# A change to a kernel

A Trainium2 kernel in raw Bass. Each change is traced through the code before it is run; then its result is given, and at the end why.

## The inputs

From the reference program:

~~~python
kernel_name = 'mk_recurrent_d2_jaxref_r8_ff32b2'
~~~

The reference program's inputs, by name, type and shape:

~~~text
L0_attn_x: float32 [2, 1024, 128]
L0_attn_q_w1: float32 [128, 512]
L0_attn_q_b1: float32 [512]
L0_attn_q_w2: float32 [512, 128]
L0_attn_q_b2: float32 [128]
L0_attn_k_w1: float32 [128, 512]
L0_attn_k_b1: float32 [512]
L0_attn_k_w2: float32 [512, 128]
L0_attn_k_b2: float32 [128]
L0_attn_v_w1: float32 [128, 512]
L0_attn_v_b1: float32 [512]
L0_attn_v_w2: float32 [512, 128]
L0_attn_v_b2: float32 [128]
L0_attn_proj_w: float32 [128, 128]
L0_attn_proj_b: float32 [128]
L0_ffn_weight: float32 [128, 128]
L0_ffn_ln_gamma: float32 [128]
L0_ffn_ln_beta: float32 [128]
L1_attn_Wq: float32 [128, 1024]
L1_attn_Wk: float32 [128, 1024]
L1_attn_Wv: float32 [128, 1024]
L1_attn_W_pre_th: float32 [16, 16]
L1_attn_W_post_th: float32 [16, 16]
L1_attn_mem_k: float32 [16, 4, 64]
L1_attn_mem_v: float32 [16, 4, 64]
L1_attn_head_scale_params: float32 [1, 16, 1, 1]
L1_attn_Wg: float32 [128, 1024]
L1_attn_bg: float32 [1024]
L1_attn_Wo: float32 [1024, 128]
L1_ffn_gate_w: float32 [8, 128]
L1_ffn_down_w: float32 [8, 64, 128]
L1_ffn_down_b: float32 [8, 64]
L1_ffn_up_w: float32 [8, 128, 64]
L1_ffn_up_b: float32 [8, 128]
~~~

## The kernel

This version passes the check below. Parts that the changes do not touch are left out, as marked.

~~~python
from contextlib import ExitStack
import concourse.bass as bass
from concourse import mybir
ALU = mybir.AluOpType
ACT = mybir.ActivationFunctionType
F32 = mybir.dt.float32
BF16 = mybir.dt.bfloat16
I32 = mybir.dt.int32
AX_X = mybir.AxisListType.X
RMAX = bass.bass_isa.ReduceOp.max
RADD = bass.bass_isa.ReduceOp.add
P = 128
# ... lines 13 to 15 left out
def program(nc, A, out, debug=None):
    B, N, D = A["L0_attn_x"].shape
    HID = A["L0_attn_q_w1"].shape[1]
    HT = HID // P
    H = A["L1_attn_W_pre_th"].shape[0]
    DH0 = D // H
    HW = A["L1_attn_Wq"].shape[1]
    DH1 = HW // H
    MEM = A["L1_attn_mem_k"].shape[1]
    E, BN, _ = A["L1_ffn_down_w"].shape
    NT = N // P
    T = B * NT
    PAIRS = H // 2
    IL = P // H
    SPLITS = 3
    KR = SPLITS * SPLITS * DH0
    KW = MEM + N
    TOPK = 64
    with ExitStack() as top:
        def sb(name, shape, dt=F32, ctx=top, side="left"):
            return ctx.enter_context(nc.sbuf_tensor(name, shape, dt, side=side))
        def ps(name, shape, ctx, dt=F32):
            return ctx.enter_context(nc.psum_tensor(name, shape, dt))
        def sem(name, ctx=top):
# ... lines 40 to 46 left out
        kron_pre = sb("kron_pre", [P, H, IL])
        kron_post = sb("kron_post", [P, H, IL])
# ... lines 49 to 52 left out
        g0_dram = nc.dram_tensor("g0_dram", [P, T, D], F32, kind="Internal").ap()
        with ExitStack() as ctx:
            x_all = sb("x_all", [P, T, D], ctx=ctx)
            xnT_all = sb("xnT_all", [P, T * P], ctx=ctx)
            g0_all = sb("g0_all", [P, T, D], ctx=ctx)
            wq8 = sb("wq8", [P, D], ctx=ctx)
            fw = sb("fw", [P, D], ctx=ctx)
            lng = sb("lng", [P, D], ctx=ctx)
            lnb = sb("lnb", [P, D], ctx=ctx)
            wpre = sb("wpre", [P, H], ctx=ctx)
            wpost = sb("wpost", [P, H], ctx=ctx)
# ... lines 64 to 69 left out
            xn = sb("xn", [P, T, D], ctx=ctx)
            xq = sb("xq", [P, T, D], ctx=ctx)
            scratch = sb("scratch", [P, T, D], ctx=ctx)
# ... lines 73 to 157 left out
            def _(dve):
# ... lines 159 to 192 left out
                for src, kron in ((wpre, kron_pre), (wpost, kron_post)):
                    link(nc.vector.tensor_tensor(kron[:], src[:].unsqueeze(2).to_broadcast([P, H, IL]),
                                                 d8[:].unsqueeze(1).to_broadcast([P, H, IL]), ALU.mult))
# ... lines 196 to 198 left out
                    ins = nc.vector.tensor_scalar(xn[:, t, :], x_all[:, t, :], mv[:, t, 0:1], rstd[:, 0, t:t + 1],
                                                  ALU.subtract, ALU.mult)
                    if t % 4 == 3:
                        ins.then_inc(xn_ready, 1)
                dve.wait_ge(xn_ready, T // 4)
                for t in range(T):
                    ins = nc.vector.bn_stats(stats2[:, t, :], xn[:, t, :])
                link(ins)
                for t in range(T):
                    ins = nc.vector.bn_aggr(mv2[:, t, :], stats2[:, t, :])
                link(ins)
                nc.vector.tensor_scalar_add(mv2[:, :, 1], mv2[:, :, 1], 1e-3).then_inc(var_ready, 1)
                dve.wait_ge(std_ready, 2)
                link(nc.vector.reciprocal(rstd[:, 1, :], std[:, 1, :]))
                for t in range(T):
                    ins = nc.vector.tensor_scalar(xq[:, t, :], xn[:, t, :], mv2[:, t, 0:1], rstd[:, 1, t:t + 1],
                                                  ALU.subtract, ALU.mult)
                link(ins)
                link(nc.vector.tensor_tensor(xq[:], xq[:], lng[:].unsqueeze(1).to_broadcast([P, T, D]), ALU.mult))
                nc.vector.tensor_tensor(xq[:], xq[:], lnb[:].unsqueeze(1).to_broadcast([P, T, D]),
                                        ALU.add).then_inc(xn2_ready, 1)
                dve.wait_ge(abs_ready, 1)
                nc.vector.reduce_max(amax[:], scratch[:].rearrange("p t d -> p (t d)"), AX_X).then_inc(sums_ready, 1)
                dve.wait_ge(reduced, 1)
                link(nc.vector.tensor_scalar(cols[:, 0:1], gsum[:], 1.0 / (D * D), None, ALU.mult))
                link(nc.vector.tensor_scalar(cols[:, 1:2], cols[:, 0:1], 1e-5, None, ALU.add))
                link(nc.vector.reciprocal(cols[:, 2:3], cols[:, 1:2]))
                link(nc.vector.tensor_scalar(wq8[:], fw[:], cols[:, 2:3], ROUND, ALU.mult, ALU.add))
                link(nc.vector.tensor_scalar(wq8[:], wq8[:], ROUND, 1.0, ALU.subtract, ALU.min))
                link(nc.vector.tensor_scalar(wq8[:], wq8[:], -1.0, None, ALU.max))
                dve.wait_ge(reduced, 2)
                link(nc.vector.reciprocal(cols[:, 3:4], gmax[:]))
                link(nc.vector.tensor_scalar(cols[:, 3:4], cols[:, 3:4], QB, None, ALU.mult))
                link(nc.vector.tensor_scalar(xq[:], xq[:], cols[:, 3:4], QB - 1e-5, ALU.mult, ALU.min))
                nc.vector.tensor_scalar(xq[:], xq[:], -QB + 1e-5, None, ALU.max).then_inc(xq_ready, 1)
                link(nc.vector.tensor_tensor(cols[:, 4:5], gmax[:], cols[:, 0:1], ALU.mult))
                nc.vector.tensor_scalar(cols[:, 4:5], cols[:, 4:5], 1.0 / QB, None, ALU.mult).then_inc(wq_ready, 1)
            @block.tensor
            def _(pe):
                pe.wait_ge(consts, 2)
                for q in range(T // 4):
                    pe.wait_ge(xn_ready, q + 1)
                    for t in range(4 * q, 4 * q + 4):
                        mm = nc.tensor.transpose(ps_t[:, q, (t % 4) * P:(t % 4 + 1) * P], xn[:, t, :], ident[:])
                    mm.then_inc(turned, 1)
                pe.wait_ge(xq_ready, 1)
                for q in range(T // 4):
                    pe.wait_ge(xnT_done, q + 1)
                    for t in range(4 * q, 4 * q + 4):
                        mm = nc.tensor.transpose(ps_t[:, q, (t % 4) * P:(t % 4 + 1) * P], xq[:, t, :], ident[:])
                    mm.then_inc(turned, 1)
                pe.wait_ge(wq_ready, 1)
                for q in range(T // 4):
                    pe.wait_ge(xqT_done, q + 1)
                    for t in range(4 * q, 4 * q + 4):
                        mm = nc.tensor.matmul(ps_y[:, q, (t % 4) * P:(t % 4 + 1) * P], xqT[:, t * P:(t + 1) * P],
                                              wq8[:], start=True, stop=True)
                    mm.then_inc(y_ready, 1)
        qk_parts = nc.dram_tensor("qk_parts", [2, SPLITS, P, N], BF16, kind="Internal").ap()
        def at_least(eng, s, value):
            if not isinstance(value, int) or value > 0:
                eng.wait_ge(s, value)
        def fresh(ctx, *names):
            sems = [sem(n, ctx) for n in names]
            with nc.Block() as reset:
                @reset.gpsimd
                def _(pool):
                    for s in sems:
                        pool.sem_clear(s)
            return sems
        with nc.Fori(0, B) as batch, ExitStack() as per_batch:
            tokens = ExitStack()
            xnT = sb("xnT", [P, KW], ctx=tokens, side="right")
            first_layer = ExitStack()
            ao = sb("ao", [P, NT, D], ctx=first_layer)
            with ExitStack() as layer0:
                va = sb("va", [P, NT, H, DH0 + 1], ctx=layer0)
                qsp = sb("qsp", [KR + 2, H, N], BF16, ctx=layer0)
                ksp = sb("ksp", [KR + 2, H, N], BF16, ctx=layer0)
                with ExitStack() as ctx:
                    xnT0 = sb("xnT0", [P, N], ctx=ctx)
                    w1 = [sb(f"{m}_w1", [P, HID], ctx=ctx) for m in "qkv"]
                    w2 = [sb(f"{m}_w2", [P, HT, D], ctx=ctx) for m in "qkv"]
                    b1 = sb("b1", [P, 3, HT], ctx=ctx)
                    b2 = sb("b2", [P, 2], ctx=ctx)
                    b2v = sb("b2v", [P, D], ctx=ctx)
                    hid = sb("hid", [P, 2, HT, 512], ctx=ctx)
                    rest = sb("rest", [P, 3, 512], ctx=ctx)
                    parts = sb("parts", [P, 2, SPLITS, N], BF16, ctx=ctx)
                    ps_h = ps("ps_h", [P, HT, 512], ctx)
                    ps_o = ps("ps_o", [P, 2, 512], ctx)
                    (q_in, k_in, v_in, ones_set, hid_ready, gelu_done, out_ready, out_read, parts_stored, spread_in,
                     step) = fresh(ctx, "q_in", "k_in", "v_in", "ones_set", "hid_ready", "gelu_done", "out_ready", "out_read",
                                   "parts_stored", "spread_in", "mlp_step")
                    there = (q_in, k_in, v_in)
                    LOADS = (5, 4, 4)
                    STEPS = [(m, c) for m in range(3) for c in range(N // 512)]
                    SCALE = float(DH0) ** -0.5
                    with nc.Block() as block:
                        @block.sync
                        def _(sp):
                            sp.dma_start(xnT0[:], xnT_dram[:, bass.ds(batch * N, N)]).then_inc(q_in, 16)
                            with nc.allow_non_contiguous_dma("biases, one value a partition"):
                                for m, name in enumerate("qkv"):
                                    sp.dma_start(w1[m][:], A[f"L0_attn_{name}_w1"]).then_inc(there[m], 16)
                                    sp.dma_start(b1[:, m, :], A[f"L0_attn_{name}_b1"].rearrange("(i p) -> p i", p=P)
                                                 ).then_inc(there[m], 16)
                                    sp.dma_start(w2[m][:], A[f"L0_attn_{name}_w2"].rearrange("(i p) d -> p i d", p=P)
# ... lines 307 to 328 stand in the diff
                            pool.wait_ge(ones_set, 1)
                            nc.gpsimd.memset(ksp[KR - DH0:KR + 2], 1.0).then_inc(ones_set, 1)
                        @block.tensor
                        def _(pe):
                            for s in range(len(STEPS) + 1):
                                if s < len(STEPS):
                                    m, c = STEPS[s]
                                    if c == 0:
                                        pe.wait_ge(there[m], 16 * LOADS[m])
                                    for i in range(HT):
                                        if s >= 1:
                                            pe.wait_ge(gelu_done, HT * (s - 1) + i + 1)
                                        nc.tensor.matmul(ps_h[:, i, :], w1[m][:, i * P:(i + 1) * P],
                                                         xnT0[:, c * 512:(c + 1) * 512],
                                                         start=True, stop=True).then_inc(hid_ready, 1)
                                if s >= 1:
                                    m, c = STEPS[s - 1]
                                    pe.wait_ge(gelu_done, HT * s)
                                    if s >= 3:
                                        pe.wait_ge(out_read, s - 2)
                                    o = ps_o[:, (s - 1) % 2, :]
# ... lines 350 to 356 stand in the diff
                                            for i in range(HT):
                                                mm = nc.tensor.matmul(o[:, t * P:(t + 1) * P], h[:, i, t * P:(t + 1) * P],
                                                                      w2[m][:, i, :], start=(i == 0), stop=(i == HT - 1))
                                    mm.then_inc(out_ready, 1)
                        @block.scalar
                        def _(act):
                            for s, (m, c) in enumerate(STEPS):
                                if s >= 2:
                                    act.wait_ge(out_ready, s - 1)
                                for i in range(HT):
                                    act.wait_ge(hid_ready, HT * s + i + 1)
                                    nc.scalar.activation(hid[:, s % 2, i, :], ps_h[:, i, :], ACT.Gelu,
                                                         bias=b1[:, m, i:i + 1]).then_inc(gelu_done, 1)
                        @block.vector
                        def _(dve):
                            n = [0]
                            def link(ins):
                                n[0] += 1
                                ins.then_inc(step, 1)
                                dve.wait_ge(step, n[0])
                            for s, (m, c) in enumerate(STEPS):
                                dve.wait_ge(out_ready, s + 1)
                                o = ps_o[:, s % 2, :]
                                if m < 2:
                                    link(nc.vector.tensor_scalar(rest[:, 0], o, b2[:, m:m + 1], (SCALE, 1.0)[m],
                                                                 ALU.add, ALU.mult))
                                    for j in range(SPLITS):
                                        part = parts[:, m, j, c * 512:(c + 1) * 512]
                                        ins = nc.vector.tensor_copy(part, rest[:, j])
                                        if j < SPLITS - 1:
                                            link(ins)
                                            link(nc.vector.tensor_tensor(rest[:, j + 1], rest[:, j], part, ALU.subtract))
                                    ins.then_inc(out_read, 1)
                                else:
                                    nc.vector.tensor_tensor(
                                        va[:, 4 * c:4 * c + 4, :, 0:DH0], o.rearrange("p (t h d) -> p t h d", t=4, d=DH0),
                                        b2v[:].rearrange("p (h d) -> p h d", d=DH0).unsqueeze(1)
                                        .to_broadcast([P, 4, H, DH0]), ALU.add).then_inc(out_read, 1)
                with ExitStack() as ctx:
                    va_cur = sb("va_cur", [P, NT, 32], ctx=ctx)
                    pt = sb("pt", [P, NT, 512], ctx=ctx)
                    mx = sb("mx", [P, NT], ctx=ctx)
                    nm = sb("nm", [NT, 2, P], BF16, ctx=ctx)
                    nm32 = sb("nm32", [NT, P], ctx=ctx)
                    ot_sb = sb("ot_sb", [P, 512], ctx=ctx)
                    rec = sb("rec", [P, 4], ctx=ctx)
                    sm = ps("sm", [P, 2, N], ctx)
                    st = ps("st", [P, 2, 512], ctx)
                    ot = ps("ot", [P, 512], ctx)
                    misc = ps("misc", [P, 512], ctx)
                    (sm_ready, sm_free, st_ready, st_free, maxes_ready, turn_ready, misc_free, negmax_part, negmax_ready, negmax_in,
                     va_ready, pv_ready, ot_copied, nat_ready, rec_ready, zeroed, gate) = fresh(
                        ctx, "sm_ready", "sm_free", "st_ready", "st_free", "maxes_ready", "turn_ready", "misc_free",
                        "negmax_part", "negmax_ready", "negmax_in", "va_ready", "pv_ready", "ot_copied", "nat_ready",
                        "rec_ready", "zeroed", "gate")
                    QC = N // 512
                    HALF = NT // 2
                    with nc.Block() as block:
                        @block.sync
                        def _(sp):
                            def negmax(h):
                                sp.wait_ge(negmax_ready, h + 1)
                                for r in range(2):
                                    sp.dma_start(qsp[KR + r:KR + r + 1, bass.ds(h, 1), :]
                                                 .rearrange("r o (t q) -> r (o t) q", q=P),
                                                 nm[:, r]).then_inc(negmax_in, 16)
                            negmax(0)
                            with sp.Fori(0, H - 1) as h:
                                negmax(h + 1)
                        @block.gpsimd
                        def _(pool):
                            nc.gpsimd.memset(va_cur[:], 0.0).then_inc(zeroed, 1)
                            pool.wait_ge(zeroed, 1)
                            with pool.Fori(0, H) as h:
                                pool.wait_ge(pv_ready, h * (2 * QC))
                                pool.sem_inc(gate, 1)
                                nc.gpsimd.tensor_copy(va_cur[:, :, 0:DH0 + 1],
                                                      va[:, :, bass.ds(h, 1), :]).then_inc(va_ready, 1)
                        @block.tensor
                        def _(pe):
# ... lines 437 to 465 left out
                            def natural(h, qc, use):
                                pe.wait_ge(ot_copied, h * QC + qc + 1)
                                pe.wait_ge(misc_free, use)
                                for j in range(4):
                                    mm = nc.tensor.matmul(misc[:, 16 * j:16 * j + DH0 + 1], ot_sb[:, j * P:(j + 1) * P],
                                                          d32[:, 0:DH0 + 1], start=True, stop=True)
# ... lines 472 to 500 left out
                            with pe.Fori(1, H - 2) as h:
                                head(h, False, 1, 1)
                            head(H - 2, False, 1, 0)
                            head(H - 1, False, 0, 0)
                            weigh(H - 1, 1, 1)
                            natural(H - 1, 1, 3 * H)
                        @block.scalar
                        def _(act):
# ... lines 509 to 520 left out
                            with act.Fori(1, H * QC) as u:
                                exps(u, False)
                            copy_sums(H * QC - 1)
                        @block.vector
                        def _(dve):
# ... lines 526 to 545 left out
                            def normalise(h, qc):
                                dve.wait_ge(nat_ready, h * QC + qc + 1)
                                m = misc[:, 0:64].rearrange("p (j c) -> p j c", c=16)
                                nc.vector.reciprocal(rec[:], m[:, :, DH0]).then_inc(rec_ready, 1)
                                dve.wait_ge(rec_ready, h * QC + qc + 1)
                                nc.vector.tensor_tensor(ao[:, 4 * qc:4 * qc + 4, bass.ds(h * DH0, DH0)], m[:, :, 0:DH0],
                                                        rec[:].unsqueeze(2).to_broadcast([P, 4, DH0]),
# ... lines 553 to 580 left out
                            with dve.Fori(1, H - 2) as h:
                                head(h, False, 1, 1)
                            head(H - 2, False, 1, 0)
                            head(H - 1, False, 0, 0)
                            normalise(H - 1, 1)
            with ExitStack() as ctx:
                xb = sb("xb", [P, NT, D], ctx=ctx)
                g1 = sb("g1", [P, NT, D], ctx=ctx)
                xb_dram = nc.dram_tensor("xb_dram", [P, NT, D], F32, kind="Internal").ap()
                g1_dram = nc.dram_tensor("g1_dram", [P, NT, D], F32, kind="Internal").ap()
                pw = sb("pw", [P, D], ctx=ctx)
                pb = sb("pb", [P, D], ctx=ctx)
                g0 = sb("g0", [P, NT, D], ctx=ctx)
                gwT = sb("gwT", [P, E], ctx=ctx)
                dw = sb("dw", [P, HT, D], ctx=ctx)
                uw = sb("uw", [P, E, BN], ctx=ctx)
                db = sb("db", [P, HT], ctx=ctx)
                ub = sb("ub", [E, D], ctx=ctx)
                aoT = sb("aoT", [P, N], ctx=ctx)
                dwT = sb("dwT", [P, HT, P], ctx=ctx)
                uwT = sb("uwT", [P, HT, D], ctx=ctx)
                hg = sb("hg", [P, HT, N], ctx=ctx)
                xn = sb("xn1", [P, NT, D], ctx=ctx)
# ... lines 604 to 609 left out
                wcol = sb("wcol", [P, HT], ctx=ctx)
# ... lines 611 to 616 left out
                (in_p, turned, copied, proj_ready, dsteps, std_in, std_out, xn_ready, pooled_ready, logits_ready,
                 route_exp, route_in, route_ready, bcast_ready, wcol_ready, hid_ready, hid_done, f_ready, f_done,
                 idx_ready, zeros_set, xb_ready, kept_out) = fresh(
# ... lines 620 to 623 left out
                with nc.Block() as block:
                    @block.sync
                    def _(sp):
                        with nc.allow_non_contiguous_dma("small weights"):
                            for dst, src in (
# ... lines 629 to 639 left out
                                sp.dma_start(dst, src).then_inc(in_p, 16)
# ... lines 641 to 653 left out
                    def _(pe):
# ... lines 655 to 665 left out
                        for q, w in enumerate((dw[:], uw[:].rearrange("p e c -> p (e c)")
                                               .rearrange("p (m c) -> p m c", c=P))):
                            for m in range(HT):
# ... lines 669 to 678 left out
                        for c in range(2):
                            for m in range(HT):
                                k = c * HT + m
                                if k >= 2:
                                    pe.wait_ge(hid_done, k - 1)
                                nc.tensor.matmul(pf[:, k % 2, :], dwT[:, m, :], xnT[:, MEM + c * 512:MEM + (c + 1) * 512],
                                                 start=True, stop=True).then_inc(hid_ready, 1)
# ... lines 686 to 690 left out
                        pe.wait_ge(hid_done, 2 * HT)
                        for q in range(2):
                            for t in range(4 * q, 4 * q + 4):
                                o = pf[:, q, (t % 4) * P:(t % 4 + 1) * P]
                                for m in range(HT):
# ... lines 696 to 700 left out
                    def _(act):
# ... lines 702 to 704 left out
                        for q, dst in enumerate((dwT, uwT)):
                            act.wait_ge(turned, q + 3)
                            nc.scalar.copy(dst[:], pa[:, q, :]).then_inc(copied, 1)
# ... lines 708 to 715 left out
                        for c in range(2):
                            for m in range(HT):
                                k = c * HT + m
                                act.wait_ge(hid_ready, k + 1)
# ... lines 720 to 725 left out
                    def _(dve):
# ... lines 727 to 732 left out
                        for q in range(2):
                            dve.wait_ge(proj_ready, q + 1)
                            half = slice(4 * q, 4 * q + 4)
                            link(nc.vector.tensor_tensor(xn[:, half, :], pp[:, q, :].rearrange("p (t d) -> p t d", d=D),
                                                         pb[:].unsqueeze(1).to_broadcast([P, 4, D]), ALU.add))
# ... lines 738 to 756 left out
                        nc.vector.tensor_scalar(pooled[:], pooled[:], 1.0 / N, None, ALU.mult).then_inc(pooled_ready, 1)
# ... lines 758 to 797 left out
                        link(nc.vector.tensor_tensor(uwT[:], uwT[:], wcol[:].unsqueeze(2).to_broadcast([P, HT, D]),
# ... lines 799 to 802 left out
            VB = 1 + (N - DH1 + P - 1) // P
            vn = sb("vn", [P, VB, HW], ctx=per_batch)
            rows_of = [MEM + DH1] + [min(P, N - DH1 - P * k) for k in range(VB - 1)]
# ... lines 806 to 808 left out
            qT = sb("qT", [P, N // GR, PAIRS, GR], ctx=query_scope)
            qT_dram = nc.dram_tensor("qT_dram", [P, N // GR, PAIRS, GR], F32, kind="Internal").ap()
            dots_dram = nc.dram_tensor("dots_dram", [N // (4 * IL), H, 4 * IL, KW], F32, kind="Internal").ap()
            tokens_dram = nc.dram_tensor("tokens_dram", [P, N], F32, kind="Internal").ap()
            at_dram = nc.dram_tensor("at_dram", [P, PAIRS * N], F32, kind="Internal").ap()
            with ExitStack() as ctx:
                w3 = [sb(f"w3_{m}", [P, HW], ctx=ctx) for m in "qkv"]
                sq = sb("sq", [P, 2, 512], ctx=ctx)
                nr = sb("nr", [H, 2, 512], ctx=ctx)
# ... lines 818 to 820 left out
                pick = sb("pick", [P, PAIRS, H], ctx=ctx)
                spread = sb("spread", [H, PAIRS, P], ctx=ctx)
# ... lines 823 to 826 left out
                (in_q, in_k, in_v, in_m, picks_set, q_ready, sq_ready, copied, sums_done, root_ready, inv_ready, spread_done,
                 scaled, msq, msum, mroot, steps, v_ready, v_done, mem_in) = fresh(
# ... lines 829 to 831 left out
                UNITS = [(w, c, r) for w in range(2) for c in range(N // 512) for r in range(PAIRS)]
# ... lines 833 to 844 left out
                with nc.Block() as block:
                    @block.sync
                    def _(sp):
                        for w, name, there in ((0, "L1_attn_Wq", in_q), (1, "L1_attn_Wk", in_k), (2, "L1_attn_Wv", in_v)):
                            sp.dma_start(w3[w][:], A[name]).then_inc(there, 16)
# ... lines 850 to 864 left out
                    def _(pool):
# ... lines 866 to 868 left out
                        for half in range(2):
                            nc.gpsimd.memset(flat[half * DH1:(half + 1) * DH1, half:PAIRS * H:H + 2], 1.0
                                             ).then_inc(picks_set, 1)
                            pool.wait_ge(picks_set, 2 + half)
                        nc.gpsimd.tensor_copy(spread[:].rearrange("h r (two d) -> h (r two) d", d=DH1),
                                              ident[0:H, 0:H].unsqueeze(2).to_broadcast([H, H, DH1])
                                              ).then_inc(picks_set, 1)
                    @block.tensor
                    def _(pe):
                        for u in range(U + LAG):
# ... lines 879 to 896 left out
                            if 1 <= u <= U:
# ... lines 898 to 903 left out
                                nc.tensor.matmul(pn[0:H, g % 2, :], pick[:, r, :], sq[:, (u - 1) % 2, :],
# ... lines 905 to 917 left out
                    def _(act):
                        for u in range(U + LAG):
# ... lines 920 to 928 left out
                            if 0 < u <= U and u % PAIRS == 0:
# ... lines 930 to 933 left out
                                nc.scalar.activation(nr[:, g % 2, :], pn[0:H, g % 2, :], ACT.Sqrt
# ... lines 935 to 973 left out
            G = N // DH1
# ... lines 975 to 984 left out
            def copies_of(s):
                whole = [k for k, rows in key_blocks(s) if rows == P]
                part = [[k] for k, rows in key_blocks(s) if rows != P]
# ... lines 988 to 995 left out
            PR = N // (2 * IL)
            PS = PR // G
            GR = 4 * IL
            GROUPS = N // GR
# ... lines 1000 to 1032 left out
            with ExitStack() as ctx:
# ... lines 1034 to 1066 left out
                (slot0, slot1, q_in0, q_in1, in0, in1, in2, qk_ready, staged, mixed, xs_ready, sampled, start_ready,
                 moved0, moved1, moved2, moved3, seen0, seen1, seen2, seen3, seen4, left_ready, pool_step, ex_ready, ex_zero, step,
                 masked, p_ready, turned, at_ready, out_saved, outside_ready, outside_sum) = fresh(
# ... lines 1070 to 1075 left out
                q_in = (q_in0, q_in1)
                dots_in = (in0, in1, in2)
                moved = (moved0, moved1, moved2, moved3)
                with nc.Block() as block:
                    @block.sync
                    def _(sp):
                        def fetch(g):
# ... lines 1083 to 1085 left out
                            sp.dma_start(qg[:, g % 2], qT_dram[:, g]).then_inc(q_in[g % 2], 16)
# ... lines 1087 to 1103 left out
                        def deliver(s):
                            sp.wait_ge(at_ready, copies_to((s + 1) * UT))
                            sp.dma_start(at_dram.rearrange("p (r n) -> p r n", n=N)
                                         [:, :, s * DH1:(s + 1) * DH1], ostage[:]).then_inc(out_saved, 16)
                        with nc.allow_non_contiguous_dma("queries of a group, rows of a unit"):
# ... lines 1109 to 1219 left out
                    def _(pe):
                        def scores(g, half, k):
                            n = tiles_to(g, half, k)
                            c0, c1 = keys_of(g)[k]
                            if half == 0 and k == 0:
                                pe.wait_ge(q_in[g % 2], 16 * (g // 2 + 1))
# ... lines 1226 to 1252 left out
                        def back(p, j, first, end):
# ... lines 1254 to 1259 left out
                            for n, ks in list(enumerate(copies_of(s)))[first:end]:
                                b = (at + n) % 2
                                at_least(pe, at_ready, at + n - 1)
                                for m, kb in enumerate(ks):
                                    rows = dict(key_blocks(s))[kb]
                                    mm = nc.tensor.matmul(pc[0:rows, b, m * P:(m + 1) * P],
                                                          ex[:, p % 2, j, first_of[kb]:first_of[kb] + rows], mix[:, j, :],
                                                          start=True, stop=True)
                                mm.then_inc(turned, 1)
                        def weigh(s):
# ... lines 1270 to 1272 left out
                            for r in range(PAIRS):
                                for k, rows in blocks:
                                    for half in range(2):
                                        h = 2 * r + half
                                        mm = nc.tensor.matmul(
                                            pc[half * DH1:(half + 1) * DH1, at % 2, r * DH1:(r + 1) * DH1],
                                            vn[0:rows, k, h * DH1:(h + 1) * DH1],
                                            aT[0:rows, k, :, h * IL:(h + 1) * IL],
# ... lines 1281 to 1308 left out
                    def _(act):
# ... lines 1310 to 1355 left out
                        def back(p, j, first, end):
# ... lines 1357 to 1360 left out
                            for n, ks in list(enumerate(copies_of(p // PS)))[first:end]:
                                b = (at + n) % 2
                                rows = dict(key_blocks(p // PS))[ks[0]]
                                act.wait_ge(turned, at + n + 1)
                                nc.scalar.copy(aT[0:rows, ks[0]:ks[-1] + 1, t % UT, :],
                                               pc[0:rows, b, 0:len(ks) * P].rearrange("p (k c) -> p k c", c=P)
# ... lines 1367 to 1403 left out
                    def _(dve):
                        n = [0]
                        def do(ins):
                            n[0] += 1
                            return ins.then_inc(step, 1)
                        def done(back=0):
                            at_least(dve, step, n[0] - back)
# ... lines 1411 to 1447 left out
                        def rounds(src, count):
                            for r in range(count):
                                for j in range(2):
                                    done(1)
                                    do(nc.vector.max(top[:, j, r, :], src[j] if r == 0 else wk[:, j, 0:src[j].shape[1]]))
                                if r < count - 1:
                                    for j in range(2):
                                        done(1)
                                        to = wk[:, j, 0:src[j].shape[1]]
                                        do(nc.vector.match_replace(to, top[:, j, r, :], src[j] if r == 0 else to, -BIG))
# ... lines 1458 to 1471 left out
                        def choose(p):
                            for r in range(PICK1 // 8):
                                for j in range(2):
                                    done(1 if r else 0)
                                    src = seg[:, j].rearrange("p s e -> p (s e)") if r == 0 else seg2[:, j]
                                    do(nc.vector.max(top[:, j, r, :], src))
                                if r == 0:
                                    do(nc.vector.tensor_reduce(lowest[:, p, :], seg[:, :, :, 7], AX_X, ALU.max))
                                if r < PICK1 // 8 - 1:
                                    for j in range(2):
                                        done(1)
                                        src = seg[:, j].rearrange("p s e -> p (s e)") if r == 0 else seg2[:, j]
                                        do(nc.vector.match_replace(seg2[:, j], top[:, j, r, :], src, -BIG))
# ... lines 1485 to 1529 left out
                        do(nc.vector.tensor_tensor(hits.rearrange("p (u e) -> p u e", e=PICK1),
                                                   left[:, first:PR, :].rearrange("p a b -> p (a b)").unsqueeze(2)
                                                   .to_broadcast([P, many, PICK1]),
                                                   ranks1[:].unsqueeze(1).to_broadcast([P, many, PICK1]), ALU.is_equal))
# ... lines 1534 to 1552 left out
            with ExitStack() as ctx:
                qT = sb("again_qT", [P, PAIRS, N], ctx=ctx)
# ... lines 1555 to 1567 left out
                (qs_zero, qs_ready, qk_ready, dots_ready, mixed, xs_ready, negmax, ex_ready, step, p_ready, turned,
                 at_ready, av_ready, av_done, gate, gate_act, restored, redone) = fresh(
# ... lines 1570 to 1572 left out
                with nc.Block() as block:
# ... lines 1574 to 1584 left out
                    def _(pool):
                        with pool.If(again > 0):
# ... lines 1587 to 1589 left out
                            def stage(s, i, j):
# ... lines 1591 to 1601 left out
                                for p2 in range(2):
                                    for half in range(2):
                                        part = slice(half * DH1, (half + 1) * DH1)
# ... lines 1605 to 1621 left out
                    def _(pe):
                        with pe.If(again > 0):
# ... lines 1624 to 1646 left out
                            def back(s, i, j):
# ... lines 1648 to 1650 left out
                                for n, ks in enumerate(copies_of(s)):
                                    b = (j * k + n) % 2
                                    at_least(pe, at_ready, at + n - 1)
                                    for m, kb in enumerate(ks):
                                        rows = dict(key_blocks(s))[kb]
                                        mm = nc.tensor.matmul(pc[0:rows, b, m * P:(m + 1) * P],
                                                              ex[:, j, first_of[kb]:first_of[kb] + rows], mix[:, j, :],
                                                              start=True, stop=True)
                                    mm.then_inc(turned, 1)
                            def weigh(s):
# ... lines 1661 to 1663 left out
                                for r in range(PAIRS):
                                    for k, rows in blocks:
                                        for half in range(2):
                                            h = 2 * r + half
                                            mm = nc.tensor.matmul(
                                                po[half * DH1:(half + 1) * DH1, r, :], vn[0:rows, k, h * DH1:(h + 1) * DH1],
                                                aT[0:rows, k, :, h * IL:(h + 1) * IL],
# ... lines 1671 to 1693 left out
                    def _(act):
                        with act.If(again > 0):
                            def front(s, i, j):
# ... lines 1697 to 1699 left out
                                for n, (c0, c1) in enumerate(pieces(s)):
# ... lines 1701 to 1710 left out
                                    dst = xs[:, q, j, c0:c1] if const else xs[:, bass.ds(q, 1), j, c0:c1]
                                    nc.scalar.copy(dst, pb[:, b, 0:c1 - c0]).then_inc(xs_ready, 1)
                            def exps(s, i):
                                for j in range(2):
# ... lines 1715 to 1726 left out
                                    src = xs[:, q, j, 0:width[s]] if const else xs[:, bass.ds(q, 1), j, 0:width[s]]
                                    nc.scalar.activation(ex[:, j, 0:width[s]], src, ACT.Exp,
                                                         bias=sc[:, j, 0:1]).then_inc(ex_ready, 1)
                            def back(s, i, j):
# ... lines 1731 to 1733 left out
                                for n, ks in enumerate(copies_of(s)):
                                    b = (j * k + n) % 2
                                    rows = dict(key_blocks(s))[ks[0]]
# ... lines 1737 to 1740 left out
                                    src = pc[0:rows, b, 0:len(ks) * P]
                                    dst = (aT[0:rows, ks[0]:ks[-1] + 1, at_u, :])
                                    nc.scalar.copy(dst, src.rearrange("p (k c) -> p k c", c=P)).then_inc(at_ready, 1)
# ... lines 1744 to 1768 left out
                    def _(dve):
                        with dve.If(again > 0):
                            CHAIN = 2 * (1 + 8 + 7 + 2)
                            def pair(s, i, parity):
                                n = [parity * CHAIN]
                                w = width[s]
                                def do(ins):
                                    n[0] += 1
                                    return ins.then_inc(step, 1)
# ... lines 1778 to 1786 left out
                                for r in range(8):
                                    for j in range(2):
                                        dve.wait_ge(step, n[0] - 1)
                                        do(nc.vector.max(top64[:, j, r, :], x[j] if r == 0 else u[j]))
                                    if r == 0:
                                        for j in range(2):
                                            dve.wait_ge(step, n[0] - 1 + j)
# ... lines 1794 to 1797 left out
                                    for j in range(2):
                                        dve.wait_ge(step, n[0] - 1)
                                        do(nc.vector.match_replace(u[j], top64[:, j, r, :], x[j] if r == 0 else u[j], -BIG))
                                for j in range(2):
                                    dve.wait_ge(ex_ready, s * UT + 2 * i + j + 1)
                                    dve.wait_ge(step, n[0] - 1)
                                    nc.vector.scalar_tensor_tensor(ex[:, j, 0:w], x[j], top64[:, j, 7, 7:8], ex[:, j, 0:w],
                                                                   ALU.is_ge, ALU.mult, accum_out=sc[:, j, 1:2]
                                                                   ).then_inc(step, 1)
                                    n[0] += 1
                                for j in range(2):
                                    dve.wait_ge(step, n[0] - 1)
                                    do(nc.vector.reciprocal(sc[:, j, 2:3], sc[:, j, 1:2]))
                                for j in range(2):
                                    dve.wait_ge(step, n[0] - 1 + j)
# ... lines 1813 to 1815 left out
                            for s in range(G):
                                with dve.Fori(0, PQ // 2) as i2:
                                    dve.sem_clear(step)
                                    pair(s, 2 * i2, 0)
                                    total = pair(s, 2 * i2 + 1, 1)
                                    dve.wait_ge(step, total)
            with ExitStack() as ctx:
                qT = sb("mixed_out", [P, PAIRS, N], ctx=ctx)
                wg = sb("wg", [P, HW], ctx=ctx)
                wo = sb("wo", [P, PAIRS, D], ctx=ctx)
                bgc = sb("bgc", [P, PAIRS], ctx=ctx)
                hs = sb("hs", [P, PAIRS], ctx=ctx)
                sig = sb("sig", [P, 2, N], ctx=ctx)
                res = sb("res", [P, NT, D], ctx=ctx)
                xb = sb("xb_again", [P, NT, D], ctx=ctx)
                g1 = sb("g1_again", [P, NT, D], ctx=ctx)
                xnT = sb("xnT_again", [P, N], ctx=ctx)
                pz = ps("pz", [P, 2, N], ctx)
                py = ps("py", [P, 2, 512], ctx)
                (in_wg, in_g, z_ready, sig_ready, gated, y_ready, s_done, res_ready, out_stored) = fresh(
                    ctx, "in_wg", "in_g", "z_ready", "sig_ready", "gated", "y_ready", "s_done", "res_ready", "out_stored")
                in_out = fresh(ctx, *[f"in_out{r}" for r in range(PAIRS)])
                (in_res,) = fresh(ctx, "in_res")
                with nc.Block() as block:
                    @block.sync
                    def _(sp):
                        with nc.allow_non_contiguous_dma("a bias and a scale for each channel"):
                            sp.dma_start(xnT[:], tokens_dram).then_inc(in_wg, 16)
                            sp.dma_start(wg[:], A["L1_attn_Wg"]).then_inc(in_wg, 16)
                            sp.dma_start(qT[:, 0, :], at_dram[:, 0:N]).then_inc(in_out[0], 16)
# ... lines 1846 to 1851 left out
                            for r in range(1, PAIRS):
                                sp.dma_start(qT[:, r, :], at_dram[:, r * N:(r + 1) * N]).then_inc(in_out[r], 16)
# ... lines 1854 to 1889 left out
                    def _(dve):
# ... lines 1891 to 1895 left out
                        for q in range(2):
                            half = slice(4 * q, 4 * q + 4)
                            dve.wait_ge(in_res, 32)
                            dve.wait_ge(y_ready, q + 1)
                            nc.vector.tensor_tensor(res[:, half, :], py[:, q, :].rearrange("p (t d) -> p t d", d=D),
# ... lines 1901 to 1904 left out
def kernel(**inputs):
# ... lines 1906 to 1910 left out
    A = {name: nc.dram_tensor(f"in_{name}", a.shape, mybir.dt.from_np(a.dtype), kind="ExternalInput").ap()
# ... lines 1912 to 1914 left out
    got = run_bass_kernel_spmd(nc, [arrays], core_ids=[0])
    return got.results[0]["out_dram"]
~~~

## The check

Each version is built for the chip and then run in the instruction-level simulator with its race detector on. The run must end, and the outputs must be finite and agree with the reference within bounds. A version can fail by a data race, a semaphore race, a deadlock, NaN or inf, wrong values, a read of memory that it has not written, or a refusal by the build. The simulator fills memory that was never written with NaN and refuses most reads of bytes that still belong to an earlier tile. The race detector takes semaphore waits and drains, with what follows from them, as order. Queue order serves between TensorE's matmuls and transposes, except in the row-tile case below; on another engine it does not order a compute instruction's write after an earlier compute instruction's read, whatever the distance. It also counts as data races, when nothing orders them, two engines on one PSUM bank and 32-partition quadrant, reads included; two matmuls from different row tiles of one tiling mode into one bank and quadrant; and two Pool instructions in which different Q7 cores both read or both write the same 16 partitions, the cores being counted from each operand's start partition. A wait on an engine's compute instruction covers its earlier compute instructions. Most reads of SBUF or PSUM bytes last written under another tensor's name are refused, padding included.

## Change 1, to the kernel above

~~~diff
--- before.py
+++ after.py
@@ -307,22 +307,24 @@
                                                  ).then_inc(there[m], 16)
                                     if m < 2:
                                         sp.dma_start(b2[:, m:m + 1], A[f"L0_attn_{name}_b2"]
-                                                     .rearrange("(p o) -> p o", o=1)).then_inc(there[m], 16)
+                                                     .rearrange("(h d) -> d h", d=DH0)).then_inc(there[m], 16)
                                 sp.dma_start(b2v[:], A["L0_attn_v_b2"].partition_broadcast(P)).then_inc(v_in, 16)
                             sp.wait_ge(ones_set, 2)
                             for m, dst in enumerate((qsp, ksp)):
-                                for c in range(2):
-                                    sp.wait_ge(out_read, 2 * m + c + 1)
-                                    half = slice(c * 512, (c + 1) * 512)
-                                    sp.dma_start(qk_parts[m].rearrange("j p n -> p j n")[:, :, half], parts[:, m, :, half]
-                                                 ).then_inc(parts_stored, 16)
-                                    sp.wait_ge(parts_stored, 16 * (2 * m + c + 1))
-                                    for i in range(SPLITS):
-                                        for j in range(SPLITS):
-                                            r = (SPLITS * i + j) * DH0
-                                            src = qk_parts[m, (i, j)[m], :, half].rearrange("(h d) n -> d h n", d=DH0)
-                                            sp.dma_start(dst[r:r + DH0, :, half], src).then_inc(spread_in, 16)
-                            sp.wait_ge(spread_in, 16 * 4 * SPLITS * SPLITS)
+                                sp.wait_ge(out_read, 2 * (m + 1))
+                                sp.dma_start(qk_parts[m].rearrange("j p n -> p j n"), parts[:, m]
+                                             ).then_inc(parts_stored, 16)
+                                sp.wait_ge(parts_stored, 16 * (m + 1))
+                                rows = qk_parts[m].rearrange("j (d h) n -> j d (h n)", h=H)
+                                for i in range(SPLITS):
+                                    if m == 0:
+                                        src = rows[i].unsqueeze(0).to_broadcast([SPLITS, DH0, H * N])
+                                    else:
+                                        src = rows
+                                    r = SPLITS * i * DH0
+                                    sp.dma_start(dst[r:r + SPLITS * DH0].rearrange("p h n -> p (h n)"), src
+                                                 ).then_inc(spread_in, 16)
+                            sp.wait_ge(spread_in, 16 * 2 * SPLITS)
                         @block.gpsimd
                         def _(pool):
                             nc.gpsimd.memset(va[:, :, :, DH0:DH0 + 1], 1.0).then_inc(ones_set, 1)
@@ -350,7 +352,8 @@
                                     h = hid[:, (s - 1) % 2]
                                     if m < 2:
                                         for i in range(HT):
-                                            mm = nc.tensor.matmul(o, w2[m][:, i, :], h[:, i, :],
+                                            by_channel = w2[m][:, i, :].rearrange("p (h d) -> p d h", d=DH0)
+                                            mm = nc.tensor.matmul(o, by_channel, h[:, i, :],
                                                                   start=(i == 0), stop=(i == HT - 1))
                                     else:
                                         for t in range(4):
~~~

### Trace

**Step 1, the hunks in order.**
- Hunk 1a: the `b2[:, m:m+1]` load reads its source as `"(h d) -> d h"` instead of `"(p o) -> p o"`. It touches `b2`, `q_in` and `k_in`.
- Hunk 1b: the store of `parts` goes from two halves to one DMA for each m. The waits on `out_read` and `parts_stored` change.
- Hunk 1c: the spread into `qsp` and `ksp` goes from 36 DMAs to 6, with a different view of `qk_parts`. The last wait on `spread_in` changes.
- Hunk 2: the stationary operand for m < 2 becomes `by_channel`, a permuted view of `w2[m][:, i, :]`. It touches `ps_o`.

**Step 2, sizes.** `misc[:, 16 * j:16 * j + DH0 + 1]` needs DH0 + 1 within 16. `kron_pre` is `[P, H, IL]`, and the transposes of `[P, D]` slices fill 128 partitions, so D = 128. The Q and K rows number KR + 2 = 9·DH0 + 2, which must be at most 128. DH0 = 8, H = 16 and KR = 72 fit all of this, and `memset(ksp[KR - DH0:KR + 2])` then starts at partition 64. `half = slice(4 * q, 4 * q + 4)` with q up to 1 gives NT = 8 and N = 1024. The symbolic argument below holds for any H·DH0 = 128.

**Step 3, the order of channels out of the matmul.** `by_channel = w2[m][:, i, :].rearrange("p (h d) -> p d h", d=DH0)` has shape [128, 8, 16] and steps 1 and 8. Stationary column d·16 + h is channel h·8 + d. Output partition 0 is channel 0, partition 1 is channel 8, partition 17 is channel 9 (d=1, h=1), and partition 127 is channel 127. The contraction axis is still the hidden unit on the partitions, matched with `h[:, i, :]`, and start/stop are untouched. Each output row holds the same sums in the same order, moved to another partition.

**Step 4, is that operand legal?** Dim 0 is the partition step, and the two later dims step inside the row, 128 elements in all. The Trainium skill's SBUF page says an operand is a start address plus up to four step/count pairs, with partitions from dim 0 alone; this fits. The element step of 8 fp32 is aligned. Does the builder want a two-dimensional `lhsT`? The printed code has a three-dimensional moving operand, `aT[0:rows, k, :, h * IL:(h + 1) * IL]`, against a two-dimensional output, so shapes are flattened there. No printed line shows the same for the stationary side. That leaves a small open risk.

**Step 5, the bias.** The DVE adds `b2[:, m:m + 1]` per partition, so partition d·16 + h needs b2[h·8 + d]. The source `"(h d) -> d h"` streams d outer and h inner: elements 0, 8, 16, ..., 120, then 1, 9, and so on. The destination `[128, 1]` takes the stream in partition order. Partition 17 gets element 9, which agrees with step 3. The scale (SCALE or 1.0) is uniform.

**Step 6, can a [8, 16] source feed a [128, 1] destination?** The counts agree at 128. The passing `negmax` DMA has a destination `"r o (t q) -> r (o t) q"` of shape [1, 8, 128] against `nm[:, r]` of [8, 128], so strict shape equality is not demanded, though that pair differs only by a unit dim. The skill's DMA page warns about an SBUF pattern whose later dim steps partitions. Here the destination stays `[128, 1]` with partitions in dim 0, and the split dims lie on the DRAM side. k would be the largest divisor of 128 and 8 up to 16, namely 8. The non-contiguous allowance encloses the loop. The addressing closes; acceptance of unequal factorings by the builder is not shown in print.

**Step 7, load counts.** q_in receives xnT0, w1, b1, w2, b2, five loads. k_in receives four, and v_in w1, b1, w2, b2v, four. `LOADS = (5, 4, 4)` stands. The DVE reads b2 after `out_ready`, which PE raises after waiting for all of `there[m]`.

**Step 8, the store.** STEPS is (0,0), (0,1), (1,0), (1,1), (2,0), (2,1). `out_read` is incremented once a step, for m < 2 on the last copy. m=0 waits for 2, so both 512-column chunks of all three splits in `parts[:, 0]` are written; earlier DVE instructions are covered. m=1 waits for 4, with the same effect. The store has [128, 3, 1024] on both sides. `parts_stored` is waited at 16, then 32. The second store is issued only after the first wait, so neither total can be filled by another DMA. Could PE stall because sync waits longer? PE waits only on `out_read` from the DVE and on ACT, never on sync's stores. No cycle arises.

**Step 9, the spread.** `rows` is `"j (d h) n -> j d (h n)"` with h=16: [3, 8, 16384], and DRAM partition d·16 + h lies at row d, block h, as step 3 lays it.
- m=0, i=0: `rows[0]` repeated three times goes into `qsp` rows 0 to 23, where the old code put part i at rows (3i + j)·8 for j = 0..2. i=1 gives rows 24 to 47, and i=2 gives 48 to 71.
- m=1: for each i, rows 24i + 8j + d take part j, which is the old (i, j)[1] = j.

Destination `"p h n -> p (h n)"` is contiguous inside a partition, so element (h, n) lands at h·1024 + n. Old and new contents agree, and the q/k pairings of splits are kept. Only the source repeats, which the DMA page allows. Counts are 24·16384 = 3·8·16384. Each row is 32 KiB, so descriptors are few.

**Step 10, the ones rows.** The memset of `ksp` rows 64 to 73 overlaps the i=2 spread at rows 64 to 71. `sp.wait_ge(ones_set, 2)` remains before the loop, so the DMA comes after both memsets. Rows 72 and 73 keep 1.0; those rows of `qsp` are still filled by `negmax`.

**Step 11, ends and batches.** Spreads number 2·3 = 6, and the wait is 16·2·3 = 96, the full total. So `qk_parts` is read completely before the block ends and before the next batch stores into it. Different DMAs in flight write disjoint destination rows. The shared `spread_in` is only waited at its complete sum, so no partial fill can satisfy it.

**Step 12, other users of the order.** V still uses `h[:, i, t * P:(t + 1) * P]` as stationary and unpermuted `w2[m]` as moving, with `b2v` in natural order. Only m < 2 is permuted, and `parts` is read only by the store. Head h and dimension d end at the same place in qsp and ksp as before.

**Step 13, weighing.** Values, waits and counts close. What remains is builder acceptance of unequal DMA factorings and of a three-dimensional stationary operand. The riskiest new access is the broadcast read of `rows[i]` into 24 partitions of `qsp`; `sp.wait_ge(parts_stored, 16 * (m + 1))` orders it, and the matching permutation in `by_channel` makes its values right. The forecast is a pass, with a build refusal as the main alternative.

Verdict before the run: it passes the check (chance of passing: 80 in 100).

### Result

The version was refused by the build.

~~~text
AssertionError: matmul: the stationary operand (lhsT) lowers to [[512, 128], [1, 8], [8, 16]], which must be a [K, M] pattern with exactly one free dimension (got 3 dims including the partition dim); slice or rearrange lhsT so its free dims merge (the compiler back end: "RHS AP can only have one free dimension")
  line 1917, in kernel: program(nc, A, out)
  line 333, in program: @block.tensor
  line 356, in _: mm = nc.tensor.matmul(o, by_channel, h[:, i, :],
~~~

## Trying a fix

Step 4 raised this only as an open risk. The message refuses the stationary operand `by_channel`, built by change 1 as `"p (h d) -> p d h"`. In its pattern, [512, 128] is the partition dim, so HT·D = 512 and HT = 4; [1, 8] is d and [8, 16] is h. Merging them would need the step of d to be 16·8 = 128, but it is 1, so two free dims remain where one is allowed. A repair has to keep the channel order d·16 + h, on which `b2` and `rows` rest, in one free dim. A Pool copy of `w2[0]` and `w2[1]` into a reordered tile gives it unit step and leaves the new DMAs alone. The other printed matmuls of this block take plain slices as stationary operand.

~~~diff
--- before.py
+++ after.py
@@ -280,4 +280,5 @@
                     w1 = [sb(f"{m}_w1", [P, HID], ctx=ctx) for m in "qkv"]
                     w2 = [sb(f"{m}_w2", [P, HT, D], ctx=ctx) for m in "qkv"]
+                    w2t = sb("w2t", [P, 2, HT, D], ctx=ctx)
                     b1 = sb("b1", [P, 3, HT], ctx=ctx)
                     b2 = sb("b2", [P, 2], ctx=ctx)
@@ -291,4 +292,5 @@
                      step) = fresh(ctx, "q_in", "k_in", "v_in", "ones_set", "hid_ready", "gelu_done", "out_ready", "out_read",
                                    "parts_stored", "spread_in", "mlp_step")
+                    (w2_turned,) = fresh(ctx, "w2_turned")
                     there = (q_in, k_in, v_in)
                     LOADS = (5, 4, 4)
@@ -331,4 +333,11 @@
                             pool.wait_ge(ones_set, 1)
                             nc.gpsimd.memset(ksp[KR - DH0:KR + 2], 1.0).then_inc(ones_set, 1)
+                            pool.wait_ge(ones_set, 2)
+                            for m in range(2):
+                                pool.wait_ge(there[m], 16 * LOADS[m])
+                                nc.gpsimd.tensor_copy(w2t[:, m].rearrange("p i (d h) -> p i d h", h=H),
+                                                      w2[m][:].rearrange("p i (h d) -> p i d h", d=DH0)
+                                                      ).then_inc(w2_turned, 1)
+                                pool.wait_ge(w2_turned, m + 1)
                         @block.tensor
                         def _(pe):
@@ -352,7 +361,7 @@
                                     h = hid[:, (s - 1) % 2]
                                     if m < 2:
+                                        pe.wait_ge(w2_turned, m + 1)
                                         for i in range(HT):
-                                            by_channel = w2[m][:, i, :].rearrange("p (h d) -> p d h", d=DH0)
-                                            mm = nc.tensor.matmul(o, by_channel, h[:, i, :],
+                                            mm = nc.tensor.matmul(o, w2t[:, m, i, :], h[:, i, :],
                                                                   start=(i == 0), stop=(i == HT - 1))
                                     else:
~~~

`w2t[:, m, i, :]` is 128 contiguous columns, one free dim, in the same order as `by_channel`. Pool waits for the complete loads, which do not depend on it, and PE waits for each copy, so no cycle arises. The wait for `ones_set` at 2 orders the memset that starts at partition 64 before the copies. The new tile takes 4 KiB a partition, which should fit. A fault in the new DMAs, hidden by the build stop, is the main remaining risk. Chance of passing: 82 in 100.

The patched version passed the check.

The run confirms that the refusal is gone and that waits, values and space hold in the simulator; the patched version was not run on a chip. The patch cures the fault. It gives up reordering inside the matmul: PE now waits for Pool's copy. No run tested the second `pool.wait_ge(w2_turned, m + 1)` alone; after the last copy Pool has nothing left in the block that it orders. The printed code shows no other place to mend.

## Why change 1 failed

The rule that decides the case comes from the message: the stationary operand must be a [K, M] pattern with exactly one free dimension. Before the change, `w2[m][:, i, :]` met it, since its 128 free elements have step 1. The spread DMAs then did the reordering from the DRAM side, so no matmul operand had to carry it.

On a chip. The build refuses this version, so no program exists and nothing reaches a chip.

The trace in hindsight. Step 4 went wrong. It reached the right operand, then argued from the SBUF page's general room for several step/count pairs. Its other support was `aT[0:rows, k, :, h * IL:(h + 1) * IL]`, which is a moving operand and says nothing of the stationary side. The step noted that no printed line shows a stationary operand with two free dims, yet the forecast kept this as a small risk.

Every other printed stationary operand, such as `w1[m][:, i * P:(i + 1) * P]`, `xqT[:, t * P:(t + 1) * P]` and `pick[:, r, :]`, has a single free run. Step 3 had the steps 1 and 8 in hand, enough to show that the new view does not merge. Step 13 then named the broadcast read of `rows[i]` as the riskiest new access, but the patched version keeps that read and passes.

The other doubt, step 6's unequal factoring of the `b2` load, did not come true: the patched version keeps that DMA. Step 8 says that PE waits only on the DVE and ACT; it also waits on sync's loads through `there[m]`. Those are issued before sync's first wait, so the finding of no cycle stands. Step 12 says that `parts` is read only by the store; the DVE also reads it, as `part` in the subtraction that makes `rest[:, j + 1]`. That read stays within each partition, so the permuted order does not disturb it.

To carry over. When a change permutes a matmul's stationary operand by a view, write out its step/count pairs and check that all free dims merge into one; a multi-dimensional moving operand elsewhere is no evidence that the stationary side may have the same form.
